# A change to a kernel

A Trainium2 kernel in raw Bass. Each change is traced through the code before it is run; then its result is given, and at the end why.

## The inputs

From the reference program:

~~~python
kernel_name = 'mk_decoder_preln_d2_seqx_r8_7bdd04'
~~~

The reference program's inputs, by name, type and shape:

~~~text
x: float32 [2, 512, 128]
ctx_1024: float32 [2, 154, 128]
L0_attn_w_qkv: float32 [3072, 128]
L0_attn_w_out: float32 [128, 1024]
L0_xattn_Wq: float32 [128, 128]
L0_xattn_bq: float32 [128]
L0_xattn_Wk: float32 [128, 128]
L0_xattn_bk: float32 [128]
L0_xattn_Wv: float32 [128, 128]
L0_xattn_bv: float32 [128]
L0_xattn_Wo: float32 [128, 128]
L0_xattn_bo: float32 [128]
L0_ffn_w_gate: float32 [352, 128]
L0_ffn_w_up: float32 [352, 128]
L0_ffn_w_down: float32 [128, 352]
L1_attn_Wq: float32 [6, 128, 128]
L1_attn_bq: float32 [6, 128]
L1_attn_Wk: float32 [6, 128, 128]
L1_attn_bk: float32 [6, 128]
L1_attn_Wv: float32 [6, 128, 128]
L1_attn_bv: float32 [6, 128]
L1_attn_Wo: float32 [6, 128, 128]
L1_attn_bo: float32 [6, 128]
L1_attn_omega: float32 [6, 8, 8]
L1_attn_g1: float32 [6, 128]
L1_attn_be1: float32 [6, 128]
L1_attn_W1: float32 [6, 128, 512]
L1_attn_bf1: float32 [6, 512]
L1_attn_W2: float32 [6, 512, 128]
L1_attn_bf2: float32 [6, 128]
L1_attn_g2: float32 [6, 128]
L1_attn_be2: float32 [6, 128]
L1_xattn_Wq: float32 [128, 128]
L1_xattn_bq: float32 [128]
L1_xattn_Wk: float32 [128, 128]
L1_xattn_bk: float32 [128]
L1_xattn_Wv: float32 [128, 128]
L1_xattn_bv: float32 [128]
L1_xattn_Wo: float32 [128, 128]
L1_xattn_bo: float32 [128]
L1_ffn_Wqkv: float32 [6, 128, 3072]
L1_ffn_q_scale: float32 [6, 64]
L1_ffn_k_scale: float32 [6, 64]
L1_ffn_Wo: float32 [6, 1024, 128]
L1_ffn_ln_g: float32 [6, 128]
L1_ffn_ln_b: float32 [6, 128]
L1_ffn_W1: float32 [6, 128, 682]
L1_ffn_b1: float32 [6, 682]
L1_ffn_W2: float32 [6, 341, 128]
L1_ffn_b2: float32 [6, 128]
~~~

## The kernel

This version passes the check below. Parts that the changes do not touch are left out, as marked.

~~~python
import math
from contextlib import ExitStack
import concourse.bass as bass
from concourse import mybir
F32 = mybir.dt.float32
BF16 = mybir.dt.bfloat16
I32 = mybir.dt.int32
ALU = mybir.AluOpType
ACT = mybir.ActivationFunctionType
AX = mybir.AxisListType.X
B, T, C = 2, 512, 128
N = B * T
NT = T // 128
S = 154
SH = S // 2
H, D = 16, 64
# ... lines 17 to 23 left out
HS, DS = 16, 8
DFF = 512
LAYERS = 6
# ... lines 27 to 34 left out
    def mark(self, key=None):
        self.n += 1
        if key is not None:
            assert key not in self.seen, key
            self.seen.add(key)
            self.book[key] = self.n
        return self.sem, 1
    def at(self, key):
        return self.sem, self.book.get(key, 1)
def build(nc, A, out, book):
    nc.disable_value_cache = True
    with ExitStack() as c:
# ... lines 47 to 52 left out
        ps = c.enter_context(nc.psum_tensor("ps", [128, 8, 512], F32))
# ... lines 54 to 63 left out
        xn = sb("xn", [128, B, T])
        big = sb("big", [128, 42580])
        class Area:
            def __init__(self, at=0):
                self.at = at
            def __call__(self, *dims):
                n = math.prod(dims)
                v = big[:, self.at:self.at + n]
                self.at += n
                assert self.at <= 42580, self.at
                if len(dims) == 2:
                    return v.rearrange("p (a b) -> p a b", a=dims[0])
                if len(dims) == 3:
                    return v.rearrange("p (a b c) -> p a b c", a=dims[0], b=dims[1])
                return v
        full = [sg(f"full{k}") for k in range(8)]
        free = [sg(f"free{k}") for k in range(8)]
# ... lines 81 to 83 left out
        centred, squared, rooted, normed = sg("centred"), sg("squared"), sg("rooted"), sg("normed")
        x_new = sg("x_new")
        def take(pe, *banks):
            for k in banks:
                t = taken[k]
                if t.n > 0:
                    pe.wait_ge(free[k].sem, t.n)
                t.mark()
# ... lines 92 to 94 left out
        def read(eng, bank, sgn, key):
            eng.wait_ge(*sgn.at(key))
            eng.sem_inc(free[bank].mark()[0], 1)
        def norm_mean_pe(pe, key, b, bank, src, wait=()):
            for w in wait:
                pe.wait_ge(*w)
            take(pe, bank)
            pe.matmul(ps[:, bank, :], mean_m[:, :], src, start=True, stop=True).then_inc(*full[bank].mark((key, b, "mean")))
        def norm_var_pe(pe, key, b, bank):
            pe.wait_ge(*squared.at((key, b)))
            take(pe, bank)
            pe.matmul(ps[:, bank, :], mean_m[:, :], sq[:, b, :], start=True, stop=True).then_inc(*full[bank].mark((key, b, "var")))
        def norm_pe(pe, key, b, bank, src, wait=()):
            norm_mean_pe(pe, key, b, bank, src, wait)
            norm_var_pe(pe, key, b, bank)
        def norm_sub_dve(dve, key, b, bank, src):
            dve.wait_ge(*full[bank].at((key, b, "mean")))
            dve.tensor_tensor(xc[:, b, :], src, ps[:, bank, :], ALU.subtract).then_inc(*centred.mark((key, b)))
            dve.wait_ge(*centred.at((key, b)))
        def norm_mul_dve(dve, key, b, out_=None):
            dve.wait_ge(*rooted.at((key, b)))
            dve.tensor_tensor(xn[:, b, :] if out_ is None else out_, xc[:, b, :], rs[:, b, :], ALU.mult).then_inc(*normed.mark((key, b)))
        def norm_dve(dve, key, b, bank, src, out_=None):
            norm_sub_dve(dve, key, b, bank, src)
            norm_mul_dve(dve, key, b, out_)
        def norm_sq_act(act, key, b, bank):
            act.wait_ge(*centred.at((key, b)))
            act.sem_inc(free[bank].mark()[0], 1)
            act.activation(sq[:, b, :], xc[:, b, :], ACT.Square).then_inc(*squared.mark((key, b)))
        def norm_root_act(act, key, b, bank, eps, scale=1.0):
            act.wait_ge(*full[bank].at((key, b, "var")))
            step(act, act_step, act.activation(rs[:, b, :], ps[:, bank, :], ACT.Ln, bias=eps5[:, eps:eps + 1], scale=scale))
            act.sem_inc(free[bank].mark()[0], 1)
            act.activation(rs[:, b, :], rs[:, b, :], ACT.Exp, scale=-0.5).then_inc(*rooted.mark((key, b)))
        def norm_act(act, key, b, bank, eps, scale=1.0):
# ... lines 130 to 186 left out
        V_BANK, V_PREV, V_LAST = (4, 4, 4, 4, 4, 5, 6, 5), {1: 0, 2: 1, 3: 2, 4: 3, 7: 5}, (4, 6, 7)
# ... lines 188 to 198 left out
        def a_v_pe(pe, key, b, i):
            kv = V_BANK[i]
# ... lines 201 to 204 left out
            hf, t = i // NT, i % NT
# ... lines 206 to 285 left out
        def a_mask_pe(pe, key, b, p, l2):
# ... lines 287 to 294 left out
            else:
                for c_ in range(2):
                    for h in range(2):
                        rows, cs = slice(64 * h, 64 * h + 64), slice(64 * c_, 64 * c_ + 64)
                        pe.matmul(ps[cs, h, 0:4 * KW], identb[rows, rows], band[rows, c_, :], start=True, stop=False,
                                  tile_position=(64 * h, 64 * c_))
# ... lines 301 to 329 left out
        def a_values_pe(pe, key, b, p):
# ... lines 331 to 338 left out
            for j in range(4):
                for c_ in range(2):
                    m = j + 4 * c_
                    vv = V if j % 2 else V2
                    for h in range(2):
                        last = pe.matmul(ps[64 * h:64 * h + 64, 6, 64 * m:64 * m + 64], vv[:, m // 2, 128 * p + 64 * h:128 * p + 64 * h + 64],
                                         PT[:, 2 * (p % 2) + c_, 256 * h + 64 * j:256 * h + 64 * j + 64], start=True, stop=True,
                                         tile_position=(0, 64 * h))
# ... lines 347 to 403 left out
        def a_v_act(act, key, b, i):
            hf, t, kv = i // NT, i % NT, V_BANK[i]
# ... lines 406 to 632 left out
        def v2_sp(sp, key, b, i):
            hf, t = i // NT, i % NT
# ... lines 635 to 639 left out
        def attn_sp(sp, key, b, l2, loads=None):
# ... lines 641 to 663 left out
        cols = lambda b: slice(T * b, T * b + T)
# ... lines 665 to 673 left out
        ctxT = keep(B, S)
        Bw = keep(4, C)
        Bb = keep(4)
        Ew = keep(4, C)
        Eb = keep(4)
        hmask = keep(4)
        rem_in = keep(1)
        ones_m = keep(4, 32)
        ones_r = keep(32)
        sel = keep(4, 128)
# ... lines 684 to 686 left out
        a2 = Area()
        qtB = a2(B, T)
        ktB = a2(B, S)
        vtB = a2(B, 2, C)
        sc_ = a2(TILES, S)
        rem = a2(TILES, S)
        pe_ = a2(TILES, S)
        pr_ = a2(TILES, S)
# ... lines 695 to 705 left out
        qa = a2(1408)
        qu = a2(1408)
# ... lines 708 to 718 stand in the diff
        rd, aT = big[:, 34816:34816 + T], big[:, 34816 + T:34816 + 2 * T]
        q_ready, k_ready, vv_ready = sg("q_ready"), sg("k_ready"), sg("vv_ready")
        picked, b_exp, b_prob, b_turn, b_ctx = sg("picked"), sg("b_exp"), sg("b_prob"), sg("b_turn"), sg("b_ctx")
        b_score, b_top, b_neg, b_inv = sg("b_score"), sg("b_top"), sg("b_neg"), sg("b_inv")
        b_normed = sg("b_normed")
        w_scaled, q4, q4_w, turned4, expg, hgate = sg("w_scaled"), sg("q4"), sg("q4_w"), sg("turned4"), sg("expg"), sg("hgate")
# ... lines 725 to 759 stand in the diff
            pe.matmul(ps[:, bank, :], w, src, start=True, stop=True).then_inc(*full[bank].mark((key, b, "y")))
        def out_dve(dve, key, b, bias, bank):
            dve.wait_ge(*full[bank].at((key, b, "y")))
            dve.scalar_tensor_tensor(x[:, cols(b)], ps[:, bank, :], bias, x[:, cols(b)], ALU.add, ALU.add)\
                .then_inc(*x_new.mark((key, b)))
            read(dve, bank, x_new, (key, b))
        B_SUM, B_DEN, B_Y = (2, 0), (3, 1), (4, 5)
        def b_qkv_pe(pe, b):
            pe.wait_ge(*normed.at(("B1", b)))
            take(pe, 0)
            pe.matmul(ps[:, 0, :], Bw[:, 0, :], xn[:, b, :], start=True, stop=True).then_inc(*full[0].mark(("B", b, "q")))
            take(pe, 1)
            pe.matmul(ps[:, 1, 0:S], Bw[:, 1, :], ctxT[:, b, :], start=True, stop=True).then_inc(*full[1].mark(("B", b, "k")))
            take(pe, 6 + b)
            for hf in range(2):
                last = pe.matmul(ps[0:SH, 6 + b, 128 * hf:128 * hf + 128], ctxT[:, b, SH * hf:SH * hf + SH], Bw[:, 2, :], start=True, stop=True)
            last.then_inc(*full[6 + b].mark(("B", b, "v")))
        def b_score_pe(pe, b):
            pe.wait_ge(*q_ready.at(("B", b)))
            pe.wait_ge(*k_ready.at(("B", b)))
# ... lines 780 to 792 left out
        def b_values_pe(pe, n):
            b, t = n // NT, n % NT
            pe.wait_ge(*b_turn.at(n))
            if t == 0:
                pe.wait_ge(*vv_ready.at(("B", b)))
# ... lines 798 to 1061 left out
        def c_h_dve(dve, b):
            for half in range(2):
# ... lines 1064 to 1068 left out
                dve.tensor_tensor(h_, e_, gate, ALU.mult).then_inc(*h_gated.mark((b, half)))
                dve.wait_ge(*h_gated.at((b, half)))
                for k in gates:
                    dve.sem_inc(free[k].mark()[0], 1)
                for i, k in enumerate(ups):
                    dve.wait_ge(*full[k].at(("C", b, 2 * half + i, 1)))
                dve.tensor_tensor(h_, h_, up, ALU.mult).then_inc(*hgate.mark((b, half)))
                dve.wait_ge(*hgate.at((b, half)))
                for k in ups:
                    dve.sem_inc(free[k].mark()[0], 1)
# ... lines 1079 to 1083 left out
        def c_out_dve(dve, b):
            dve.wait_ge(*full[3].at(("C", b, "y")))
            dve.tensor_tensor(x[:, cols(b)], x[:, cols(b)], ps[:, 3, :], ALU.add).then_inc(*x_new.mark(("C", b)))
            read(dve, 3, x_new, ("C", b))
        def c_dve(dve):
            c_x_dve(dve, 0, lambda: out_dve(dve, "B", 1, Bb[:, 3:4], B_Y[1]))
            norm_dve(dve, "C1", 1, 7, x[:, cols(1)])
# ... lines 1091 to 1096 left out
            norm_sub_dve(dve, "D0", 0, 4, x[:, cols(0)])
            step(dve, dve_step, dve.memset(den_eps, 1e-6))
            dve.wait_ge(d_const, 64)
            d_om_dve(dve, 0)
            c_out_dve(dve, 1)
# ... lines 1102 to 1150 stand in the diff
                for c_ in range(4):
# ... lines 1152 to 1160 stand in the diff
                    last.then_inc(*full[6 + den].mark(("E", b, "o", den)))
                elif den:
                    last.then_inc(*e_used.mark((b, i)))
# ... lines 1164 to 1189 stand in the diff
        def e_act(act):
            for b in range(B):
                act.wait_ge(*full[0].at(("E", b, "max")))
                act.activation(mT, ps[:, 0, :], ACT.Copy, scale=-1.0).then_inc(*e_neg.mark(b))
                read(act, 0, e_neg, b)
                if b == 0:
                    norm_sq_act(act, "E1", 1, 6)
                else:
                    norm_sq_act(act, "F0", 0, 6)
                for i in range(5):
                    if i >= 2:
                        act.wait_ge(*e_used.at((b, i - 2)))
# ... lines 1202 to 1208 stand in the diff
                    if i == 0:
                        if b == 0:
# ... lines 1211 to 1251 stand in the diff
            dve.wait_ge(*normed.at(("F0", 0)))
            shift_dve(dve, 0, (moved, 1))
            f_tab_dve(dve, 0)
            e_divide_dve(dve, 1)
# ... lines 1256 to 1264 stand in the diff
        vv_one = sg("vv_one")
        a4 = Area()
        o = a4(N)
# ... lines 1268 to 1270 left out
        omr = a4(DS)
# ... lines 1272 to 1282 left out
        DW2 = a4(8, C)
# ... lines 1284 to 1286 left out
        VP = HS * (C + DS)
        Qz = Area(10740)(B, 4, T)
# ... lines 1289 to 1296 left out
        rel = Qz
        om_ready, d_q, d_k, d_v, d_sq = sg("om_ready"), sg("d_q"), sg("d_k"), sg("d_v"), sg("d_sq")
        phi, ktok, own_only, state, masked, d_norm = sg("phi"), sg("ktok"), sg("own_only"), sg("state"), sg("masked"), sg("d_norm")
        summed, den_copied = sg("summed"), sg("den_copied")
        affine, relued = sg("affine"), sg("relued")
# ... lines 1302 to 1308 left out
        HALVES = B * LAYERS
# ... lines 1310 to 1351 left out
                          start=False, stop=True, tile_position=(64 * g, 0)).then_inc(*full[k].mark(("D", l, b, "phi", j, g)))
# ... lines 1353 to 1393 left out
        def d_num_pe(pe, l, b, ch):
# ... lines 1395 to 1402 left out
            pe.wait_ge(*masked.at((l, b, ch, 3)))
# ... lines 1404 to 1412 left out
        def d_bias_pe(pe, l, b):
            ff_wait(pe, l)
            pe.wait_ge(*den_copied.at((l, b)))
            pe.matmul(ps[:, 5, 0:2], centre_m[:, :], Db[:, l % 2, 0:6:5], start=True, stop=True).then_inc(*full[5].mark(("D", "bias", l)))
        def d_out_pe(pe, l, c_):
            if B * l + c_ >= 1:
                pe.wait_ge(*rooted.at(("D2", *before(l, c_))))
            else:
                pe.wait_ge(*centred.at(("D0", 1)))
            pe.matmul(ps[:, 4, :], centre_m[:, :], o[:, cols(c_)], start=True, stop=False)
            pe.wait_ge(*wo_centred.at(l))
            pe.wait_ge(*d_norm.at((l, c_)))
            pe.matmul(ps[:, 4, :], DWo[:, l % 2, :], num_a[:, c_, :], start=False, stop=True).then_inc(*full[4].mark(("D", l, c_, "wo")))
        def d_var1_pe(pe, l, c_):
            pe.wait_ge(*squared.at(("D1", l, c_)))
            if c_ == 0:
                pe.wait_ge(*bias_centred.at(l))
            else:
                pe.wait_ge(*den_copied.at((l, c_)))
            pe.matmul(ps[:, 5, :], mean_m[:, :], sq[:, c_, :], start=True, stop=True).then_inc(*full[5].mark(("D1", l, c_, "var")))
        def d_up_pe(pe, l, c_, f_):
            if f_ < 2:
                pe.wait_ge(*affine.at((l, c_)))
            else:
# ... lines 1437 to 1451 stand in the diff
            pe.matmul(ps[:, 4, :], mean_m[:, :], sq[:, c_, :], start=True, stop=True).then_inc(*full[4].mark(("D2", l, c_, "var")))
        def d0_mean_pe(pe):
            pe.wait_ge(*x_new.at(("C", 1)))
            pe.matmul(ps[:, 4, :], mean_m[:, :], x[:, cols(1)], start=True, stop=True).then_inc(*full[4].mark(("D0", 1, "mean")))
# ... lines 1456 to 1461 left out
        def d0_root_act(act):
            act.wait_ge(*full[5].at(("D0", 1, "var")))
            step(act, act_step, act.activation(rs[:, 1, :], ps[:, 5, :], ACT.Ln, bias=eps5[:, 0:1]))
            act.activation(rs[:, 1, :], rs[:, 1, :], ACT.Exp, scale=-0.5).then_inc(*rooted.mark(("D0", 1)))
        def d0_mul_dve(dve):
            norm_mul_dve(dve, "D0", 1, o[:, cols(1)])
            dve.wait_ge(*normed.at(("D0", 1)))
            dve.sem_inc(o_ready, 1)
        def d_pe_half(pe, h):
# ... lines 1471 to 1473 left out
            if tl:
                d_out_pe(pe, *tl)
            else:
                d0_mean_pe(pe)
# ... lines 1478 to 1485 stand in the diff
                d_phi_pe(pe, *hd, 0)
                d_kt_pe(pe, *hd)
            if not tl:
                d0_var_pe(pe)
            if tl:
                d_up_pe(pe, *tl, 0)
# ... lines 1492 to 1499 stand in the diff
            if hd:
                d_state_pe(pe, *hd)
                d_scores_pe(pe, *hd, 1)
            if tl:
                d_down_pe(pe, *tl, hd)
            if hd:
# ... lines 1506 to 1513 stand in the diff
                d_scores_pe(pe, *hd, 3)
                d_num_pe(pe, *hd, 2)
                d_den_pe(pe, *hd)
# ... lines 1517 to 1527 stand in the diff
                act.activation(dsq[:, b, j, :], dq[:, b, j, :], ACT.Square).then_inc(*d_sq.mark((l, b, j)))
        def d_kf_act(act, l, b):
            for g in range(2):
                k = phi_bank[1][g]
                act.wait_ge(*full[k].at(("D", l, b, "phi", 1, g)))
                act.activation(Kf[b][:, g, :], ps[:, k, :], ACT.Exp, bias=eps5[:, 2:3]).then_inc(*phi.mark((l, b, 1, g)))
        def d_qz_act(act, l, b, g, odd):
# ... lines 1535 to 1537 left out
            ins = act.activation(Qz[:, b, 2 * g + odd, :], ps[:, k, :], ACT.Exp, bias=eps5[:, 4 + odd:5 + odd])
            if odd:
                ins.then_inc(*phi.mark((l, b, 0, g)))
        def d_kt_act(act, l, b):
            for g in range(2):
                act.wait_ge(*full[6 + g].at(("D", l, b, "kt", g)))
                act.activation(Kt[:, 3 * b:3 * b + 3, 128 * g:128 * g + 128], ps[:, 6 + g, 0:384].rearrange("p (a c) -> p a c", a=3),
                               ACT.Copy).then_inc(*ktok.mark((l, b, g)))
        def d_den_act(act, l, b):
            act.wait_ge(*full[5].at(("D", l, b, "den")))
            act.activation(recd[:, b, :], ps[:, 5, :], ACT.Ln, bias=den_eps).then_inc(*den_copied.mark((l, b)))
            act.wait_ge(*den_copied.at((l, b)))
            act.activation(recd[:, b, :], recd[:, b, :], ACT.Exp, scale=-1.0).then_inc(*d_inverted.mark((l, b)))
        def d_sq_norm_act(act, key, l, c_):
            act.wait_ge(*centred.at((key, l, c_)))
            act.activation(sq[:, c_, :], xc[:, c_, :], ACT.Square).then_inc(*squared.mark((key, l, c_)))
        def d_rsqrt_act(act, key, l, c_, bank):
            act.wait_ge(*full[bank].at((key, l, c_, "var")))
            step(act, act_step, act.activation(rs[:, c_, :], ps[:, bank, :], ACT.Ln, bias=eps5[:, 0:1]))
            act.activation(rs[:, c_, :], rs[:, c_, :], ACT.Exp, scale=-0.5).then_inc(*rooted.mark((key, l, c_)))
        def d_h1_act(act, l, c_):
            ff_wait(act, l)
            act.wait_ge(*normed.at(("D1", l, c_)))
            act.activation(h1[:, c_, :], xn[:, c_, :], ACT.Identity, bias=Db[:, l % 2, 2:3], scale=Db[:, l % 2, 1:2]).then_inc(*affine.mark((l, c_)))
        def d_o_act(act, l, c_):
            act.wait_ge(*normed.at(("D2", l, c_)))
            act.activation(o[:, cols(c_)], xn[:, c_, :], ACT.Identity, bias=Db[:, l % 2, 4:5], scale=Db[:, l % 2, 3:4]).then_inc(o_ready, 1)
        def d_relu_act(act, l, c_, f_):
            k = 4 + f_ % 2
            act.wait_ge(*full[k].at(("D", l, c_, "f", f_)))
            act.activation(rel[:, c_, f_, :], ps[:, k, :], ACT.Relu, bias=Db[:, l % 2, 6 + f_:7 + f_]).then_inc(*relued.mark((l, c_, f_)))
        def d_act_half(act, h):
# ... lines 1570 to 1572 left out
            if tl:
                d_sq_norm_act(act, "D1", *tl)
# ... lines 1575 to 1577 left out
                d_kf_act(act, *hd)
            if tl:
# ... lines 1580 to 1587 stand in the diff
                d_qz_act(act, *hd, 0, 1)
                d_qz_act(act, *hd, 1, 0)
# ... lines 1590 to 1592 left out
            if tl:
                d_relu_act(act, *tl, 0)
# ... lines 1595 to 1617 stand in the diff
                dve.tensor_scalar(dq[:, b, j, :], ps[:, qk_bank[j], :], DS ** -0.25, Dqk[:, 2 + j:3 + j], ALU.mult, ALU.add).then_inc(*done.mark((l, b)))
        def d_v_dve(dve, l, b):
            dve.wait_ge(d_zero, 16 * B * NT)
            dve.wait_ge(*full[2].at(("D", l, b, "v")))
            dve.tensor_tensor(Vz[:, NT * b:NT * b + NT, :].rearrange("p t (h w) -> p t h w", h=HS)[:, :, :, 0:DS],
                              ps[:, 2, :].rearrange("p (t h d) -> p t h d", t=NT, d=DS),
                              bv.rearrange("p (h d) -> p h d", d=DS).unsqueeze(1).to_broadcast([128, NT, HS, DS]),
                              ALU.add).then_inc(*d_v.mark((l, b)))
        def d_scan_dve(dve, l, b, g):
# ... lines 1627 to 1629 left out
            step(dve, dve_step, dve.tensor_tensor_scan(dsq[:, b, 1 - g, :], Kf[b][:, g, :], Kf[b][:, g, :], 0.0, ALU.add, ALU.max))
        def d_sum_dve(dve, l, b, g):
            dve.wait_ge(*q_full.at((l, b, g)))
            ins = dve.tensor_tensor(dsq[:, b, 1 - g, :], dsq[:, b, 1 - g, :], Qf[:, b, g, :], ALU.mult)
            if g == 1:
                ins.then_inc(*summed.mark((l, b)))
        def d_state_dve(dve, l, b):
            dve.wait_ge(*full[7].at(("D", l, b, "st")))
            dve.tensor_tensor(st[:, 3 * b:3 * b + 3, :].rearrange("p c (g d) -> p (c g) d", g=2), ps[:, 7, 0:384].rearrange("p (c d) -> p c d", d=64),
                              own.unsqueeze(1).to_broadcast([128, 6, 64]), ALU.mult).then_inc(*own_only.mark((l, b)))
            dve.wait_ge(*own_only.at((l, b)))
            dve.sem_inc(state.mark((l, b, 0))[0], 1)
            for ch in range(1, 3):
                dve.tensor_tensor(st[:, 3 * b + ch, :], st[:, 3 * b + ch - 1, :], st[:, 3 * b + ch, :], ALU.add).then_inc(*state.mark((l, b, ch)))
                dve.wait_ge(*state.at((l, b, ch)))
        def d_mask_dve(dve, l, b, ch):
# ... lines 1646 to 1649 left out
            for r in range(4):
                dve.wait_ge(*full[r].at(("D", l, b, ch, r)))
                dve.tensor_tensor(sT[:, ch % 2, r, :].rearrange("p (g i) -> p g i", g=4), ps[:, r, :].rearrange("p (g i) -> p g i", g=4),
                                  tri.unsqueeze(1).to_broadcast([128, 4, 128]), ALU.mult).then_inc(*masked.mark((l, b, ch, r)))
        def d_a_dve(dve, l, c_):
            dve.wait_ge(*full[6].at(("D", l, c_, "num", NT - 1)))
            dve.wait_ge(*d_inverted.at((l, c_)))
            dve.tensor_tensor(num_a[:, c_, :], ps[:, 6, :], recd[:, c_, :], ALU.mult).then_inc(*d_norm.mark((l, c_)))
        def d_centre_dve(dve, key, l, c_, bank, done, w):
            dve.wait_ge(*full[bank].at(("D", l, c_, done)))
            dve.tensor_scalar(xc[:, c_, :], ps[:, bank, :], Dbc[:, l % 2, w:w + 1], None, ALU.add).then_inc(*centred.mark((key, l, c_)))
        def d_wo_dve(dve, l):
# ... lines 1662 to 1665 left out
            step(dve, dve_step, dve.tensor_scalar(Dmean, Dmean, 1.0 / C, None, ALU.mult))
            dve.tensor_scalar(Wl, Wl, Dmean[:, 4:5], None, ALU.subtract).then_inc(*wo_centred.mark(l))
            dve.tensor_tensor(W2l, W2l, Dmean[:, 0:4].unsqueeze(2).to_broadcast([128, 4, C]), ALU.subtract).then_inc(*w2_centred.mark(l))
        def d_bias_dve(dve, l):
            dve.wait_ge(*full[5].at(("D", "bias", l)))
            dve.tensor_copy(Dbc[:, l % 2, :], ps[:, 5, 0:2]).then_inc(*bias_centred.mark(l))
            dve.wait_ge(*bias_centred.at(l))
        def d_om_dve(dve, l):
# ... lines 1674 to 1676 left out
            step(dve, dve_step, dve.tensor_scalar(Dqk[:, 2:4], Dqk[:, 0:2], DS ** -0.25, None, ALU.mult))
            dve.tensor_tensor(Om.rearrange("p (a d) -> p a d", d=DS), OmS.rearrange("p (a d) -> p a d", d=DS),
                              omr.unsqueeze(1).to_broadcast([128, 2 * HS, DS]), ALU.mult).then_inc(*om_ready.mark(l))
        def d_scale_norm_dve(dve, key, l, c_):
            dve.wait_ge(*rooted.at((key, l, c_)))
            dve.tensor_tensor(xn[:, c_, :], xc[:, c_, :], rs[:, c_, :], ALU.mult).then_inc(*normed.mark((key, l, c_)))
        def d_sum_x_dve(dve, b):
            o_wait(dve, LAYERS, b)
            dve.tensor_tensor(x[:, cols(b)], x[:, cols(b)], o[:, cols(b)], ALU.add).then_inc(*x_new.mark(("D", b)))
        def d_dve_half(dve, h):
            hd, tl = head_of(h), tail_of(h)
            if tl:
# ... lines 1689 to 1698 stand in the diff
                d_centre_dve(dve, "D1", *tl, 4, "wo", 0)
            if not tl:
                norm_sub_dve(dve, "D0", 1, 4, x[:, cols(1)])
            if hd:
                d_v_dve(dve, *hd)
                if hd[1] == 0:
                    d_wo_dve(dve, hd[0])
# ... lines 1706 to 1713 stand in the diff
                if not tl:
                    d0_mul_dve(dve)
# ... lines 1716 to 1718 left out
                d_sum_dve(dve, *hd, 1)
            if tl:
# ... lines 1721 to 1728 stand in the diff
                d_mask_dve(dve, *hd, 3)
                if hd[1] == 1 and hd[0] + 1 < LAYERS:
                    d_om_dve(dve, hd[0] + 1)
        def d_pool(pool):
            for h in range(HALVES):
                l, b = head_of(h)
# ... lines 1735 to 1744 stand in the diff
            rows = slice(128 * l, 128 * l + 128)
            for dst, src in ((Dw.rearrange("p a b -> p (a b)"), A["D_w"][rows, 0:3 * C]), (Dqk[:, 0:2], A["D_qk"][rows, :]), (omr, A["D_om"][rows, :]),
                             (bv, A["D_bv"][rows, :])):
                sp.dma_start(dst, src).then_inc(qkv_in, 16)
        def ff_weights_d(sp, l):
            rows, i = slice(128 * l, 128 * l + 128), l % 2
            for dst, src in ((DWo[:, i, :], A["D_w"][rows, 3 * C:4 * C]), (Db[:, i, :], A["D_b"][rows, :]), (DW1[:, i, :], A["D_w1"][rows, :]),
                             (DW2[:, 4 * i:4 * i + 4, :].rearrange("p a b -> p (a b)"), A["D_w2"][rows, :])):
                sp.dma_start(dst, src).then_inc(ff_in[i], 16)
        def d_sp(sp):
            sp.wait_ge(*x_new.at(("A", 1)))
            for n in range(B * NT):
                sp.dma_start(Vz[:, n, :], A["zero"]).then_inc(d_zero, 16)
            sp.wait_ge(*x_new.at(("B", 1)))
# ... lines 1759 to 1765 left out
            for l in range(LAYERS - 1):
# ... lines 1767 to 1869 left out
        def f_tab_act(act, l, i):
            act.wait_ge(scl_in, 16 * (l + 1))
            act.wait_ge(*k_part.at((("F", l - 1), B - 1, NP - 1, 1)))
            for j in (2 * i, 2 * i + 1):
                ins = act.activation(tab[:, j, :], tab0[:, j, :], ACT.Copy, scale=scl[:, i:i + 1])
# ... lines 1875 to 1904 left out
            dve.tensor_tensor(x[:, cols(1)], ps[:, 6, :], frs, ALU.mult).then_inc(*normed.mark(("F0", 1)))
# ... lines 1906 to 1924 left out
        def f_tab_dve(dve, l):
            dve.wait_ge(scl_in, 16 * (l + 1))
            dve.wait_ge(f_const, 80)
            for j in range(4):
                ins = dve.tensor_scalar(tab[:, j, :], tab0[:, j, :], scl[:, j // 2:j // 2 + 1], None, ALU.mult)
# ... lines 1930 to 2074 left out
def more(a, f, np):
# ... lines 2076 to 2083 left out
    a["ones_m"] = np.tile(np.arange(32) // DS == np.arange(4)[:, None], (128, 1, 1)).astype(np.float32)
# ... lines 2085 to 2087 left out
    for j, n in enumerate(("gate", "up")):
        for ch in range(3):
            part = f("L0_ffn_w_" + n)[128 * ch:128 * ch + 128]
# ... lines 2091 to 2096 left out
    rows = lambda v: v.reshape(-1, v.shape[-1])
# ... lines 2098 to 2118 left out
    def parts(v):
# ... lines 2120 to 2130 left out
def kernel(**inp):
# ... lines 2132 to 2150 left out
    part = np.arange(128) % 32 // 8
# ... lines 2152 to 2183 left out
~~~

## The check

Each version is built for the chip and then run in the instruction-level simulator with its race detector on. The run must end, and the outputs must be finite and agree with the reference within bounds. A version can fail by a data race, a semaphore race, a deadlock, NaN or inf, wrong values, a read of memory that it has not written, or a refusal by the build. The simulator fills memory that was never written with NaN and refuses most reads of bytes that still belong to an earlier tile.

## Change 1, to the kernel above

~~~diff
--- before.py
+++ after.py
@@ -708,11 +708,12 @@
         qb = a2(2, 88)
         eg = a2(NT, I0)
         a3 = Area(24576)
-        qt = a3(T)
-        kt = a3(S)
-        VE = a3(4, 160)
-        VR = a3(4, 32)
-        KB = a3(4, S)
+        a5 = Area(4096)
+        qtE = [a(T) for a in (a3, a5)]
+        ktE = [a(S) for a in (a3, a5)]
+        VE = [a(4, 160) for a in (a3, a5)]
+        VR = [a(4, 32) for a in (a3, a5)]
+        KB = [a(4, S) for a in (a3, a5)]
         PT_ = a3(8, T)
         mx = a3(NT, 128)
         mT = a3(T)
@@ -725,35 +726,37 @@
         h_gated, sil_step, pool_step = sg("h_gated"), sg("sil_step"), sg("pool_step")
         kb_ready, e_max, e_neg, e_exp, e_used = sg("kb_ready"), sg("e_max"), sg("e_neg"), sg("e_exp"), sg("e_used")
         e_inv, e_norm = sg("e_inv"), sg("e_norm")
-        def qkv_pe(pe, key, b, w):
-            pe.wait_ge(*normed.at((key + "1", b)))
-            take(pe, 0)
-            pe.matmul(ps[:, 0, :], w[:, 0, :], xn[:, b, :], start=True, stop=True).then_inc(*full[0].mark((key, b, "q")))
+        def e_kv_pe(pe, b):
             take(pe, 1)
-            pe.matmul(ps[:, 1, 0:S], w[:, 1, :], ctxT[:, b, :], start=True, stop=True).then_inc(*full[1].mark((key, b, "k")))
+            pe.matmul(ps[:, 1, 0:S], Ew[:, 1, :], ctxT[:, b, :], start=True, stop=True).then_inc(*full[1].mark(("E", b, "k")))
+            pe.matmul(ps[:, 1, 256:384], ctxT[:, b, 0:128], Ew[:, 2, :], start=True, stop=True)
+            for i in range(4):
+                last = pe.matmul(ps[32 * i:32 * i + 32, 1, 384:512], ctxT[:, b, S - 32:S], Ew[:, 2, :],
+                                 start=True, stop=True, tile_position=(0, 32 * i))
+            last.then_inc(*full[1].mark(("E", b, "v")))
+        def e_q_pe(pe, b):
+            pe.wait_ge(*normed.at(("E1", b)))
             take(pe, 2)
-            pe.matmul(ps[:, 2, 0:128], ctxT[:, b, 0:128], w[:, 2, :], start=True, stop=True)
-            for i in range(4):
-                last = pe.matmul(ps[32 * i:32 * i + 32, 2, 128:256], ctxT[:, b, S - 32:S], w[:, 2, :],
-                                 start=True, stop=True, tile_position=(0, 32 * i))
-            last.then_inc(*full[2].mark((key, b, "v")))
-        def qkv_act(act, key, b, bias):
-            act.wait_ge(*full[0].at((key, b, "q")))
-            act.activation(qt, ps[:, 0, :], ACT.Identity, bias=bias[:, 0:1]).then_inc(*q_ready.mark((key, b)))
-            read(act, 0, q_ready, (key, b))
-            act.wait_ge(*full[1].at((key, b, "k")))
-            act.activation(kt, ps[:, 1, 0:S], ACT.Identity, bias=bias[:, 1:2]).then_inc(*k_ready.mark((key, b)))
-            read(act, 1, k_ready, (key, b))
-            act.wait_ge(*full[2].at((key, b, "v")))
-            act.activation(VE.rearrange("p c (i w) -> p c i w", w=40)[:, :, :, 0:DS],
-                           ps[:, 2, 0:128].rearrange("p (c i d) -> p c i d", c=4, i=4), ACT.Copy)
+            pe.matmul(ps[:, 2, :], Ew[:, 0, :], xn[:, b, :], start=True, stop=True).then_inc(*full[2].mark(("E", b, "q")))
+        def e_k_act(act, b):
+            act.wait_ge(*full[1].at(("E", b, "k")))
+            act.activation(ktE[b], ps[:, 1, 0:S], ACT.Identity, bias=Eb[:, 1:2]).then_inc(*k_ready.mark(("E", b)))
+        def e_q_act(act, b):
+            act.wait_ge(*full[2].at(("E", b, "q")))
+            act.activation(qtE[b], ps[:, 2, :], ACT.Identity, bias=Eb[:, 0:1]).then_inc(*q_ready.mark(("E", b)))
+            read(act, 2, q_ready, ("E", b))
+        def e_v_act(act, b):
+            act.wait_ge(*vv_one.at(("zero", b)))
+            act.wait_ge(*full[1].at(("E", b, "v")))
+            act.activation(VE[b].rearrange("p c (i w) -> p c i w", w=40)[:, :, :, 0:DS],
+                           ps[:, 1, 256:384].rearrange("p (c i d) -> p c i d", c=4, i=4), ACT.Copy)
             for i in range(4):
                 rows = slice(32 * i, 32 * i + 32)
-                ins = act.activation(VR[rows, :, DS * i:DS * i + DS],
-                                     ps[rows, 2, 128:256].rearrange("p (c w) -> p c w", c=4)[:, :, DS * i:DS * i + DS],
+                ins = act.activation(VR[b][rows, :, DS * i:DS * i + DS],
+                                     ps[rows, 1, 384:512].rearrange("p (c w) -> p c w", c=4)[:, :, DS * i:DS * i + DS],
                                      ACT.Copy, scale=rem_in[rows, 0:1])
-            ins.then_inc(*vv_ready.mark((key, b)))
-            read(act, 2, vv_ready, (key, b))
+            ins.then_inc(*vv_ready.mark(("E", b)))
+            read(act, 1, vv_ready, ("E", b))
         def out_pe(pe, key, b, w, src, wait, bank):
             pe.wait_ge(*wait)
             take(pe, bank)
@@ -1102,49 +1105,53 @@
             norm_mul_dve(dve, "D0", 0, o[:, cols(0)])
             dve.wait_ge(*normed.at(("D0", 0)))
             dve.sem_inc(o_ready, 1)
-        E_OUT = (3, 5)
-        def e_max_pe(pe, b):
+        E_OUT = (5, 5)
+        def e_max_pe(pe, b, u):
+            t, j, hf = u // 4, u // 2 % 2, u % 2
+            if u == 0:
+                pe.wait_ge(*q_ready.at(("E", b)))
+                pe.wait_ge(*kb_ready.at(b))
+            if u < 2:
+                take(pe, 2 * hf, 2 * hf + 1)
+            else:
+                pe.wait_ge(*e_max.at((b, u - 2)))
+            for r in (2 * hf, 2 * hf + 1):
+                rows = slice(32 * r, 32 * r + 32)
+                last = pe.matmul(ps[:, r, 0:2 * S], qtE[b][rows, 128 * t:128 * t + 128],
+                                 KB[b][rows, 2 * j:2 * j + 2, :].rearrange("p a b -> p (a b)"),
+                                 start=True, stop=True, tile_position=(32 * r, 0))
+            last.then_inc(*full[2 * hf + 1].mark(("E", b, "u", u)))
+        def e_turn_pe(pe, b):
             for t in range(NT):
-                if (b, t) == (1, 1):
-                    e_y_pe(pe, 0)
-                for j in range(2):
-                    for r in range(4):
-                        take(pe, 4 * j + r)
-                    for r in range(4):
-                        rows = slice(32 * r, 32 * r + 32)
-                        last = pe.matmul(ps[:, 4 * j + r, 0:2 * S], qt[rows, 128 * t:128 * t + 128],
-                                         KB[rows, 2 * j:2 * j + 2, :].rearrange("p a b -> p (a b)"),
-                                         start=True, stop=True, tile_position=(32 * r, 0))
-                    last.then_inc(*full[4 * j + 3].mark(("E", b, t, j)))
-            for t in range(NT):
-                pe.wait_ge(*e_max.at((b, t, 1)))
+                pe.wait_ge(*e_max.at((b, 4 * t + 3)))
                 if t == 0:
                     take(pe, 0)
                 last = pe.transpose(ps[:, 0, 128 * t:128 * t + 128], mx[:, t, :], ident[:, :])
             last.then_inc(*full[0].mark(("E", b, "max")))
-        def e_bank(i, c_):
-            return (1 + 4 * i + c_) % 6
+        def e_bank(b, i, c_):
+            return (1 + 4 * i + c_ + (2 if b == 0 and i >= 3 else 0)) % 6
         def e_score_pe(pe, b, i):
             for c_ in range(4):
-                take(pe, e_bank(i, c_))
+                take(pe, e_bank(b, i, c_))
             for add in range(2):
                 if add and i == 0:
                     pe.wait_ge(*e_neg.at(b))
-                mov = mT if add else qt
+                mov = mT if add else qtE[b]
                 for part in range(1 if i < 4 else 4):
                     for c_ in range(4):
-                        rows, k = slice(32 * c_, 32 * c_ + 32), e_bank(i, c_)
+                        rows, k = slice(32 * c_, 32 * c_ + 32), e_bank(b, i, c_)
                         if i < 4:
-                            w = sel[rows, i, :] if add else KB[rows, i, 0:128]
+                            w = sel[rows, i, :] if add else KB[b][rows, i, 0:128]
                             last = pe.matmul(ps[:, k, :], w, mov[rows, :], start=not add, stop=bool(add), tile_position=(32 * c_, 0))
                         else:
-                            w = sel[rows, part, 0:32] if add else KB[rows, part, S - 32:S]
+                            w = sel[rows, part, 0:32] if add else KB[b][rows, part, S - 32:S]
                             last = pe.matmul(ps[32 * part:32 * part + 32, k, :], w, mov[rows, :], start=not add, stop=bool(add),
                                              tile_position=(32 * c_, 32 * part))
                         if add and part == (0 if i < 4 else 3):
                             last.then_inc(*full[k].mark(("E", b, "s", i, c_)))
         def e_out_pe(pe, b, i):
             if i == 0:
+                pe.wait_ge(*vv_ready.at(("E", b)))
                 take(pe, 6)
                 take(pe, 7)
             for den in range(2):
@@ -1152,9 +1159,9 @@
                     if not den:
                         pe.wait_ge(*e_exp.at((b, i, c_)))
                     if i < 4:
-                        w = ones_m[:, i, :] if den else VE[:, c_, 32 * i:32 * i + 32]
+                        w = ones_m[:, i, :] if den else VE[b][:, c_, 32 * i:32 * i + 32]
                     else:
-                        w = ones_r if den else VR[:, c_, :]
+                        w = ones_r if den else VR[b][:, c_, :]
                     last = pe.matmul(ps[32 * c_:32 * c_ + 32, 6 + den, :], w, PT_[:, 4 * (i % 2) + c_, :],
                                      start=i == 0, stop=i == 4, tile_position=(0, 32 * c_))
                 if i == 4:
@@ -1164,26 +1171,33 @@
         def e_y_pe(pe, b):
             out_pe(pe, "E", b, Ew[:, 3, :], aT, b_ctx.at(("E", b)), E_OUT[b])
         def e_pe(pe):
-            for b in range(B):
-                pe.wait_ge(*q_ready.at(("E", b)))
-                pe.wait_ge(*kb_ready.at(b))
-                e_max_pe(pe, b)
-                if b == 0:
-                    norm_mean_pe(pe, "E1", 1, 6, x[:, cols(1)], (x_new.at(("D", 1)),))
-                else:
-                    norm_mean_pe(pe, "F0", 0, 6, x[:, cols(0)], (x_new.at(("E", 0)),))
-                pe.wait_ge(*vv_ready.at(("E", b)))
-                e_score_pe(pe, b, 0)
-                if b == 0:
-                    norm_var_pe(pe, "E1", 1, 7)
-                else:
-                    norm_var_pe(pe, "F0", 0, 7)
-                for i in range(5):
-                    if i < 4:
-                        e_score_pe(pe, b, i + 1)
-                    e_out_pe(pe, b, i)
-                if b == 0:
-                    qkv_pe(pe, "E", 1, Ew)
+            e_turn_pe(pe, 0)
+            norm_mean_pe(pe, "E1", 1, 6, x[:, cols(1)], (x_new.at(("D", 1)),))
+            e_score_pe(pe, 0, 0)
+            norm_var_pe(pe, "E1", 1, 7)
+            e_score_pe(pe, 0, 1)
+            e_out_pe(pe, 0, 0)
+            e_score_pe(pe, 0, 2)
+            e_out_pe(pe, 0, 1)
+            e_kv_pe(pe, 1)
+            e_q_pe(pe, 1)
+            e_score_pe(pe, 0, 3)
+            e_out_pe(pe, 0, 2)
+            e_score_pe(pe, 0, 4)
+            e_out_pe(pe, 0, 3)
+            e_out_pe(pe, 0, 4)
+            for u in range(4 * NT):
+                if u == 8:
+                    e_y_pe(pe, 0)
+                e_max_pe(pe, 1, u)
+            e_turn_pe(pe, 1)
+            norm_mean_pe(pe, "F0", 0, 6, x[:, cols(0)], (x_new.at(("E", 0)),))
+            e_score_pe(pe, 1, 0)
+            norm_var_pe(pe, "F0", 0, 7)
+            for i in range(5):
+                if i < 4:
+                    e_score_pe(pe, 1, i + 1)
+                e_out_pe(pe, 1, i)
         def e_bias_act(act, b):
             act.wait_ge(*e_norm.at(b))
             act.activation(aT, aT, ACT.Identity, bias=Eb[:, 2:3]).then_inc(*b_ctx.mark(("E", b)))
@@ -1202,7 +1216,7 @@
                     elif b > 0 and i == 0:
                         act.wait_ge(*full[7].at(("E", b - 1, "o", 1)))
                     for c_ in range(4):
-                        k = e_bank(i, c_)
+                        k = e_bank(b, i, c_)
                         act.wait_ge(*full[k].at(("E", b, "s", i, c_)))
                         act.activation(PT_[:, 4 * (i % 2) + c_, :], ps[:, k, :], ACT.Exp, scale=DS ** -0.5).then_inc(*e_exp.mark((b, i, c_)))
                         read(act, k, e_exp, (b, i, c_))
@@ -1211,41 +1225,42 @@
                             norm_root_act(act, "E1", 1, 7, 0)
                         else:
                             norm_root_act(act, "F0", 0, 7, 0)
+                    if (b, i) == (0, 2):
+                        e_k_act(act, 1)
+                        e_q_act(act, 1)
+                        e_v_act(act, 1)
                 act.wait_ge(*full[7].at(("E", b, "o", 1)))
                 step(act, act_step, act.activation(rd, ps[:, 7, :], ACT.Ln))
                 act.sem_inc(free[7].mark()[0], 1)
                 act.activation(rd, rd, ACT.Exp, scale=-1.0).then_inc(*e_inv.mark(b))
                 if b == 0:
-                    qkv_act(act, "E", 1, Eb)
                     e_bias_act(act, 0)
         def e_kb_dve(dve, b):
             dve.wait_ge(*k_ready.at(("E", b)))
-            dve.tensor_tensor(KB, kt.unsqueeze(1).to_broadcast([128, 4, S]), hmask.unsqueeze(2).to_broadcast([128, 4, S]), ALU.mult)\
+            dve.tensor_tensor(KB[b], ktE[b].unsqueeze(1).to_broadcast([128, 4, S]), hmask.unsqueeze(2).to_broadcast([128, 4, S]), ALU.mult)\
                 .then_inc(*kb_ready.mark(b))
-        def e_max_dve(dve, b):
-            for t in range(NT):
-                for j in range(2):
-                    dve.wait_ge(*full[4 * j + 3].at(("E", b, t, j)))
-                    dve.tensor_reduce(mx[:, t, :].rearrange("p (r i) -> p r i", r=4)[:, :, 2 * j:2 * j + 2],
-                                      ps[:, 4 * j:4 * j + 4, 0:2 * S].rearrange("p r (i k) -> p r i k", i=2), AX, ALU.max)\
-                        .then_inc(*e_max.mark((b, t, j)))
-                    dve.wait_ge(*e_max.at((b, t, j)))
-                    for r in range(4):
-                        dve.sem_inc(free[4 * j + r].mark()[0], 1)
-                if (b, t) == (1, 0):
-                    out_dve(dve, "E", 0, Eb[:, 3:4], E_OUT[0])
+        def e_max_dve(dve, b, u):
+            t, j, hf = u // 4, u // 2 % 2, u % 2
+            dve.wait_ge(*full[2 * hf + 1].at(("E", b, "u", u)))
+            dve.tensor_reduce(mx[:, t, :].rearrange("p (r i) -> p r i", r=4)[:, 2 * hf:2 * hf + 2, 2 * j:2 * j + 2],
+                              ps[:, 2 * hf:2 * hf + 2, 0:2 * S].rearrange("p r (i k) -> p r i k", i=2), AX, ALU.max).then_inc(*e_max.mark((b, u)))
+            if u >= 4 * NT - 2:
+                for r in (2 * hf, 2 * hf + 1):
+                    read(dve, r, e_max, (b, u))
         def e_divide_dve(dve, b):
             dve.wait_ge(*e_inv.at(b))
             dve.wait_ge(*full[6].at(("E", b, "o", 0)))
             dve.tensor_tensor(aT, ps[:, 6, :], rd, ALU.mult).then_inc(*e_norm.mark(b))
             read(dve, 6, e_norm, b)
         def e_dve(dve):
-            dve.wait_ge(*vv_one.at("zero"))
-            e_max_dve(dve, 0)
             norm_dve(dve, "E1", 1, 6, x[:, cols(1)])
-            e_divide_dve(dve, 0)
             e_kb_dve(dve, 1)
-            e_max_dve(dve, 1)
+            for u in range(4 * NT):
+                if u == 4:
+                    e_divide_dve(dve, 0)
+                if u == 10:
+                    out_dve(dve, "E", 0, Eb[:, 3:4], E_OUT[0])
+                e_max_dve(dve, 1, u)
             norm_sub_dve(dve, "F0", 0, 6, x[:, cols(0)])
             aside_dve(dve, 0)
             norm_mul_dve(dve, "F0", 0, x[:, cols(0)])
@@ -1256,9 +1271,11 @@
         def e_pool(pool):
             pool.wait_ge(*x_new.at(("D", 0)))
             pool.memset(mx, 0.0)
-            pool.memset(VE, 0.0)
-            pool.memset(VR, 0.0).then_inc(*vv_one.mark("zero"))
+            pool.memset(VE[0], 0.0)
+            pool.memset(VR[0], 0.0).then_inc(*vv_one.mark(("zero", 0)))
             pool.wait_ge(*x_new.at(("D", 1)))
+            pool.memset(VE[1], 0.0)
+            pool.memset(VR[1], 0.0).then_inc(*vv_one.mark(("zero", 1)))
             step(pool, pool_step, pool.memset(xsh[64:128, :, 0:1], 0.0))
             pool.memset(P, 0.0)
             pool.memset(V2, 0.0).then_inc(*zeroed.mark("F"))
@@ -1437,15 +1454,18 @@
                 pe.wait_ge(*relued.at((l, c_, f_ - 2)))
             k = 4 + f_ % 2
             pe.matmul(ps[:, k, :], DW1[:, l % 2, 128 * f_:128 * f_ + 128], h1[:, c_, :], start=True, stop=True).then_inc(*full[k].mark(("D", l, c_, "f", f_)))
-        def d_down_pe(pe, l, c_, nxt):
+        def d_down_part_pe(pe, l, c_, f_):
+            pe.wait_ge(*relued.at((l, c_, f_)))
+            last = pe.matmul(ps[:, 7, :], DW2[:, 4 * (l % 2) + f_, :], rel[:, c_, f_, :], start=False, stop=f_ == 3)
+            if f_ == 3:
+                last.then_inc(*full[7].mark(("D", l, c_, "f2")))
+        def d_down_pe(pe, l, c_, nxt, parts=range(4)):
             if nxt:
                 pe.wait_ge(*own_only.at(nxt))
             pe.matmul(ps[:, 7, :], centre_m[:, :], h1[:, c_, :], start=True, stop=False)
             pe.wait_ge(*w2_centred.at(l))
-            for f_ in range(4):
-                pe.wait_ge(*relued.at((l, c_, f_)))
-                last = pe.matmul(ps[:, 7, :], DW2[:, 4 * (l % 2) + f_, :], rel[:, c_, f_, :], start=False, stop=f_ == 3)
-            last.then_inc(*full[7].mark(("D", l, c_, "f2")))
+            for f_ in parts:
+                d_down_part_pe(pe, l, c_, f_)
         def d_var2_pe(pe, l, c_):
             pe.wait_ge(*squared.at(("D2", l, c_)))
             pe.wait_ge(*relued.at((l, c_, 2)))
@@ -1478,8 +1498,6 @@
             if hd:
                 d_v_pe(pe, *hd)
                 d_phi_pe(pe, *hd, 1)
-            else:
-                norm_mean_pe(pe, "E1", 0, 0, x[:, cols(0)], (x_new.at(("D", 0)),))
             if tl:
                 d_var1_pe(pe, *tl)
             if hd:
@@ -1492,8 +1510,6 @@
                 d_up_pe(pe, *tl, 1)
             if hd:
                 d_scores_pe(pe, *hd, 0)
-            else:
-                norm_var_pe(pe, "E1", 0, 0)
             if tl:
                 d_up_pe(pe, *tl, 2)
                 d_up_pe(pe, *tl, 3)
@@ -1506,8 +1522,6 @@
                 d_num_pe(pe, *hd, 0)
                 d_scores_pe(pe, *hd, 2)
                 d_num_pe(pe, *hd, 1)
-            else:
-                qkv_pe(pe, "E", 0, Ew)
             if tl:
                 d_var2_pe(pe, *tl)
             if hd:
@@ -1517,11 +1531,35 @@
                 d_num_pe(pe, *hd, 3)
                 if hd[1] == 0:
                     d_bias_pe(pe, *hd)
+        def d_last_pe(pe, l, c_):
+            norm_mean_pe(pe, "E1", 0, 0, x[:, cols(0)], (x_new.at(("D", 0)),))
+            e_kv_pe(pe, 0)
+            d_out_pe(pe, l, c_)
+            norm_var_pe(pe, "E1", 0, 0)
+            d_var1_pe(pe, l, c_)
+            e_q_pe(pe, 0)
+            e_max_pe(pe, 0, 0)
+            e_max_pe(pe, 0, 1)
+            for f_ in range(4):
+                d_up_pe(pe, l, c_, f_)
+                if f_ > 0:
+                    e_max_pe(pe, 0, 1 + f_)
+            e_max_pe(pe, 0, 5)
+            d_down_pe(pe, l, c_, None, range(1))
+            for f_ in range(1, 4):
+                e_max_pe(pe, 0, 5 + f_)
+                d_down_part_pe(pe, l, c_, f_)
+            for u in range(9, 13):
+                e_max_pe(pe, 0, u)
+            d_var2_pe(pe, l, c_)
+            for u in range(13, 16):
+                e_max_pe(pe, 0, u)
         def d_pe(pe):
             pe.wait_ge(d_const, 64)
             take(pe, *range(8))
-            for h in range(HALVES + 1):
+            for h in range(HALVES):
                 d_pe_half(pe, h)
+            d_last_pe(pe, LAYERS - 1, B - 1)
         def d_sq_act(act, l, b):
             for j, done in ((1, d_k), (0, d_q)):
                 act.wait_ge(*done.at((l, b)))
@@ -1580,8 +1618,6 @@
                 d_rsqrt_act(act, "D1", *tl, 5)
             if hd:
                 d_qz_act(act, *hd, 0, 0)
-            else:
-                norm_sq_act(act, "E1", 0, 0)
             if tl:
                 d_h1_act(act, *tl)
             if hd:
@@ -1595,23 +1631,33 @@
                 d_relu_act(act, *tl, 1)
             if hd:
                 d_kt_act(act, *hd)
-            else:
-                norm_root_act(act, "E1", 0, 0, 0)
             if tl:
                 d_relu_act(act, *tl, 2)
                 d_relu_act(act, *tl, 3)
-            if not hd:
-                act.wait_ge(*vv_one.at("zero"))
-                qkv_act(act, "E", 0, Eb)
             if tl:
                 d_sq_norm_act(act, "D2", *tl)
                 d_rsqrt_act(act, "D2", *tl, 4)
                 d_o_act(act, *tl)
             if hd:
                 d_den_act(act, *hd)
+        def d_last_act(act, l, c_):
+            norm_sq_act(act, "E1", 0, 0)
+            e_k_act(act, 0)
+            d_sq_norm_act(act, "D1", l, c_)
+            norm_root_act(act, "E1", 0, 0, 0)
+            d_rsqrt_act(act, "D1", l, c_, 5)
+            e_q_act(act, 0)
+            d_h1_act(act, l, c_)
+            for f_ in range(4):
+                d_relu_act(act, l, c_, f_)
+            e_v_act(act, 0)
+            d_sq_norm_act(act, "D2", l, c_)
+            d_rsqrt_act(act, "D2", l, c_, 4)
+            d_o_act(act, l, c_)
         def d_act(act):
-            for h in range(HALVES + 1):
+            for h in range(HALVES):
                 d_act_half(act, h)
+            d_last_act(act, LAYERS - 1, B - 1)
         def d_qk_dve(dve, l, b):
             for j, done in ((1, d_k), (0, d_q)):
                 dve.wait_ge(*full[qk_bank[j]].at(("D", l, b, "qk", j)))
@@ -1689,10 +1735,6 @@
                 d_a_dve(dve, *tl)
             if hd:
                 d_qk_dve(dve, *hd)
-            else:
-                for k in range(4):
-                    dve.sem_inc(free[k].mark()[0], 1)
-                d_sum_x_dve(dve, 0)
             if tl:
                 if tl[1] == 0:
                     d_bias_dve(dve, tl[0])
@@ -1706,8 +1748,6 @@
                 d_scan_dve(dve, *hd, 0)
             if tl:
                 d_scale_norm_dve(dve, "D1", *tl)
-            if not hd:
-                norm_dve(dve, "E1", 0, 0, x[:, cols(0)])
             if hd:
                 d_scan_dve(dve, *hd, 1)
                 d_mask_dve(dve, *hd, 0)
@@ -1721,8 +1761,6 @@
                 d_centre_dve(dve, "D2", *tl, 7, "f2", 1)
             if hd:
                 d_mask_dve(dve, *hd, 2)
-            else:
-                e_kb_dve(dve, 0)
             if tl:
                 d_scale_norm_dve(dve, "D2", *tl)
             if hd:
@@ -1735,10 +1773,29 @@
                 for g in range(2):
                     pool.wait_ge(*phi.at((l, b, 0, g)))
                     pool.tensor_tensor(Qf[:, b, g, :], Qz[:, b, 2 * g, :], Qz[:, b, 2 * g + 1, :], ALU.add).then_inc(*q_full.mark((l, b, g)))
+        def d_last_dve(dve, l, c_):
+            d_sum_x_dve(dve, 0)
+            dve.wait_ge(*masked.at((l, c_, NT - 1, 3)))
+            for k in range(4):
+                dve.sem_inc(free[k].mark()[0], 1)
+            d_a_dve(dve, l, c_)
+            norm_sub_dve(dve, "E1", 0, 0, x[:, cols(0)])
+            d_centre_dve(dve, "D1", l, c_, 4, "wo", 0)
+            e_kb_dve(dve, 0)
+            norm_mul_dve(dve, "E1", 0)
+            d_scale_norm_dve(dve, "D1", l, c_)
+            dve.wait_ge(*vv_one.at(("zero", 0)))
+            for u in range(10):
+                e_max_dve(dve, 0, u)
+            d_centre_dve(dve, "D2", l, c_, 7, "f2", 1)
+            for u in range(10, 16):
+                e_max_dve(dve, 0, u)
+            d_scale_norm_dve(dve, "D2", l, c_)
+            d_sum_x_dve(dve, 1)
         def d_dve(dve):
-            for h in range(HALVES + 1):
+            for h in range(HALVES):
                 d_dve_half(dve, h)
-            d_sum_x_dve(dve, 1)
+            d_last_dve(dve, LAYERS - 1, B - 1)
             for k in range(4, 8):
                 dve.sem_inc(free[k].mark()[0], 1)
         def qkv_weights(sp, l):
~~~

### Trace

1. Hunks in order.
 - Allocation: `qt`, `kt`, `VE`, `VR`, `KB` become pairs, b=0 from `a3` at 24576 and b=1 from `a5` at 4096.
 - `qkv_pe`/`qkv_act` split into `e_kv_pe`, `e_q_pe`, `e_k_act`, `e_q_act`, `e_v_act`. k and v now share bank 1, q moves to bank 2.
 - `e_max_pe` becomes per-unit u in 0..15 over banks 0-3; `E_OUT` becomes (5, 5); `e_bank` takes b.
 - `e_out_pe` waits `vv_ready`; `e_pe` is reordered.
 - `e_act`, `e_kb_dve`, `e_max_dve`, `e_dve` and `e_pool` follow, the last with two zero keys.
 - `d_down_pe` is split in parts.
 - The last half of D is cut out of the `d_*_half` functions and rewritten as `d_last_pe`, `d_last_act`, `d_last_dve`.

2. Allocation sums. b=0: qtE 24576-25088, ktE to 25242, VE to 25882, VR to 26010, KB to 26626, then `PT_` to 30722, `mx` to 31234, `mT` to 31746. These are the old offsets. b=1: qtE 4096-4608, ktE to 4762, VE to 5402, VR to 5530, KB to 6146. `rd` at 34816 is clear of both. D's buffers near 4096 stand partly in left-out lines. The memsets of `VE[1]`, `VR[1]` follow `pool.wait_ge(*x_new.at(("D", 1)))`, D's last sum, so D's tail is over by then. F's layout is not printed and stays open.

3. Who zeroes VE before ACT fills it? `e_v_act` waits `vv_one.at(("zero", b))`, and `e_pool` marks that key on the `VR[b]` memset. The VE memset precedes it on Pool, and each core serves its own partitions in order. That closes for both b.

4. `take` and frees. `take` waits `free[k].sem` for `t.n`, the number of earlier takes of bank k, then marks. So each take needs one free for every earlier take. Entering D, `take(pe, *range(8))` takes every bank once. Call the takes of bank k through that one X. Then the next take waits for X frees, and the printed D code gives the X-th one by `for k in range(4): dve.sem_inc(free[k].mark()[0], 1)` in `d_last_dve`, after `masked` of chunk 3. Banks 0-3 have no D reader after that mask, since the numerators read `sT` and write bank 6.

5. Bank 0 in `d_last_pe`. `norm_mean_pe(... "E1", 0, 0 ...)` takes at X. `norm_sq_act` frees (X+1). `norm_var_pe` takes at X+1. `norm_root_act` frees (X+2). `e_max_pe(pe, 0, 0)` takes at X+2. Both ACT lines stand early in `d_last_act`, so bank 0 works.

6. Bank 2: `e_q_pe` takes at X. `e_q_act` frees through `read(act, 2, q_ready, ...)`, before `d_h1_act`. The take at u=1 waits X+1 and is met. Bank 3 at u=1 waits only for DVE's free. Both work.

7. Bank 1: `e_kv_pe(pe, 0)` takes at X. Which line gives free X+1? `e_k_act` reads bank 1 but has no `read` call. The only release is `read(act, 1, vv_ready, ("E", b))` at the end of `e_v_act`. The next take of bank 1 is in `e_max_pe(pe, 0, 0)`: u=0, hf=0, `take(pe, 2 * hf, 2 * hf + 1)` = `take(pe, 0, 1)`, waiting `free[1]` at X+1. So PE at u=0 depends on `e_v_act(act, 0)`.

8. Where does ACT place it? `d_last_act` runs `norm_sq_act`, `e_k_act`, `d_sq_norm_act`, `norm_root_act`, `d_rsqrt_act`, `e_q_act`, `d_h1_act`, then `for f_ in range(4): d_relu_act(...)`, and only then `e_v_act(act, 0)`. `d_relu_act` with f_=0 waits `full[4].at(("D", l, c_, "f", 0))`, which `d_up_pe(pe, l, c_, 0)` increments. On PE that call stands after `e_max_pe(pe, 0, 0)` and `e_max_pe(pe, 0, 1)`.

9. Does PE get that far, and can the wait be met another way? `q_ready` and `kb_ready` first: DVE does `d_sum_x_dve`, frees, `d_a_dve`, `norm_sub_dve`, `d_centre_dve` (from `d_out_pe`), `e_kb_dve` (from `e_k_act`), `norm_mul_dve` (rooted after `norm_var_pe`); PE then issues `e_q_pe` and ACT answers with `q_ready`. So PE reaches `take(pe, 0, 1)`, passes bank 0 and stops on bank 1. ACT finishes `d_h1_act` and stops at relu 0. DVE enters `e_max_dve(dve, 0, 0)` and waits for `full[1]` of u=0, which PE has not issued. Pool has marked its zero and then waits for `x_new` of ("D", 1), the last line of `d_last_dve`. None of the printed functions running there gives another free of bank 1. A surplus free from earlier phases would save it, but the book of takes and frees pairs one to one in every printed user; the left-out users cannot be counted here. The cycle is PE(`free[1]`) → ACT(`e_v_act` behind relu 0) → PE(`d_up_pe` behind u=0). Each engine holds its own program order at a semaphore wait, and the TensorE page of the Trainium skill limits its reordering to LDWEIGHTS pulled ahead, with matmuls in program order. Nothing breaks the cycle.

10. A separate place: the k matmul increments `full[1]`, and PE goes on writing columns 256-511 of bank 1 while `e_k_act` may read columns 0-153. The PSUM page of the Trainium skill says two engines on one bank and quadrant collide even at disjoint columns. Is it met here? For b=0 the read stands behind `norm_sq_act`, which needs the mean matmul, a DVE subtraction and a square; the five small matmuls follow the k matmul directly. No semaphore orders them, so the hazard is possible but is unlikely to overlap in time, and the bytes are disjoint.

11. Later banks, briefly. `e_bank(0, 3, c_)` gives 3, 4, 5, 0 and `e_bank(0, 4, c_)` gives 1, 2, 3, 4. The e_kv/e_q takes of 1 and 2 for b=1 are released by ACT after i=2, before the scores of i=4 need them, and PE has issued everything ACT needs by then. No cycle there.

12. Split of `d_down_pe`: relued f_=0 opens the group in bank 7, parts 1-3 add, and stop is at f_=3. Units between them write banks 0-3 only, so the accumulation in bank 7 holds.

13. Weighing: the cycle on bank 1 in step 9 holds on every schedule and is met at the first unit of E's maxima. The bank sharing in step 10 comes slightly earlier but only as a possibility. The forecast is a hang, with PE waiting on `free[1]` and ACT on the first relu of D's last tail.

Verdict before the run: it deadlocks (chance of passing: 4 in 100).

### Result

The version failed with a data race.

~~~text
PsumBankConflict: PSUM bank conflict (core 0): Activation READ(ps) and the earlier PE WRITE(ps) both use PSUM bank 1, partitions 0-31, and nothing orders them: the earlier instruction is PE instruction #2761 and engine Activation is only synchronized with PE instructions through #2760.
Prior Instruction I-4780 :  PE Matmult out=[dt.float32@ps_set+768:[[4096, 128], [1, 128]]] in=[dt.float32@fix_set+1080:[[3400, 128], [1, 128]], dt.float32@fix_set:[[3400, 128], [1, 128]]] start_tensor_calc=True stop_tensor_calc=True tile_size=(128, 128) tile_position=(0, 0) 
Current Instruction I-14195 : ACT Activation wait:S[full1]>=110 out=[dt.float32@big_set+25088:[[42580, 128], [1, 154]]] in=[dt.float32@ps_set+512:[[4096, 128], [1, 154]], dt.float32@fix_set+1337:[[3400, 128], [1, 1]], 1, 0] func=ActivationFunctionType.Identity  update:S[k_ready]++1
~~~

## Trying a fix

Step 10: `e_k_act` for b=0 waits only for `full[1]` 110, PE #2760, the k product; #2761 writes v at ps+768, bank 1. The read needs the v count. Steps 7-9's cycle remains: `e_v_act` must precede the relus. `d_a_dve` returns before `d_sum_x_dve`, likely guarding Pool's memsets.

~~~diff
--- before.py
+++ after.py
@@ -740,5 +740,5 @@
             pe.matmul(ps[:, 2, :], Ew[:, 0, :], xn[:, b, :], start=True, stop=True).then_inc(*full[2].mark(("E", b, "q")))
         def e_k_act(act, b):
-            act.wait_ge(*full[1].at(("E", b, "k")))
+            act.wait_ge(*full[1].at(("E", b, "v")))
             act.activation(ktE[b], ps[:, 1, 0:S], ACT.Identity, bias=Eb[:, 1:2]).then_inc(*k_ready.mark(("E", b)))
         def e_q_act(act, b):
@@ -1648,8 +1648,8 @@
             d_rsqrt_act(act, "D1", l, c_, 5)
             e_q_act(act, 0)
+            e_v_act(act, 0)
             d_h1_act(act, l, c_)
             for f_ in range(4):
                 d_relu_act(act, l, c_, f_)
-            e_v_act(act, 0)
             d_sq_norm_act(act, "D2", l, c_)
             d_rsqrt_act(act, "D2", l, c_, 4)
@@ -1775,9 +1775,9 @@
                     pool.tensor_tensor(Qf[:, b, g, :], Qz[:, b, 2 * g, :], Qz[:, b, 2 * g + 1, :], ALU.add).then_inc(*q_full.mark((l, b, g)))
         def d_last_dve(dve, l, c_):
+            d_a_dve(dve, l, c_)
             d_sum_x_dve(dve, 0)
             dve.wait_ge(*masked.at((l, c_, NT - 1, 3)))
             for k in range(4):
                 dve.sem_inc(free[k].mark()[0], 1)
-            d_a_dve(dve, l, c_)
             norm_sub_dve(dve, "E1", 0, 0, x[:, cols(0)])
             d_centre_dve(dve, "D1", l, c_, 4, "wo", 0)
~~~

For both b the k read now follows every write of bank 1 by `e_kv_pe`, and bank 1 is freed before relu 0, so PE can pass u=0. Pool's zeroing needs only `x_new` of ("D", 0), so the earlier `e_v_act` closes no new cycle. The DVE order puts Pool behind D's last numerators, as before the change. Unprinted layouts near 4096, F's early loads above all, remain the main risk. Chance of passing: 70 in 100.

The patched version failed with a data race.

~~~text
RaceCondition: Serialization hazard (Pool instruction with Q7 core 4 writing SBUF partitions 64-79 then Pool instruction with Q7 core 0 writing SBUF partitions 64-79): the earlier instruction is Pool instruction #108 and engine Pool is only synchronized with Pool instructions through #106 when the current instruction issues; two Q7 cores both reading, or both writing, the same 16 SBUF partitions at the same time can corrupt data and hang the Pool engine (seen on trn2 hardware). Make the Pool engine wait for the earlier instruction's completion before it issues the current one.
Earlier instruction:
I-21701 :  PL Memset out=[dt.float32@big_set+5402:[[42580, 128], [1, 128]]] mode=Const constant=0  update:S[vv_one]++1
Current instruction:
I-21702 :  PL Memset out=[dt.float32@xsh_set+65536:[[1024, 64], [512, 2]]] mode=Const constant=0  update:S[pool_step]++1
~~~

### A second try, on top of the first

The run stops elsewhere: no conflict on bank 1 is reported and the build ends no longer at `e_k_act`, so the first fault is gone and one it hid now shows. Pool #108 is `pool.memset(VR[1], 0.0)`, over 128 partitions, core 4 writing 64-79. The next memset, of `xsh[64:128, :, 0:1]`, starts at partition 64, so core 0 writes 64-79. Pool is synchronized only through #106, the `VR[0]` memset, by way of the `vv_one` wait in `d_last_dve` and `x_new` of ("D", 1). The change set it off by placing the two b=1 memsets after that wait. Step 3 looked at each core's own order only. A repair can make Pool wait for #108: its `vv_one` mark exists already, and a wait there keeps the order of the memsets.

~~~diff
--- before.py
+++ after.py
@@ -1277,4 +1277,5 @@
             pool.memset(VE[1], 0.0)
             pool.memset(VR[1], 0.0).then_inc(*vv_one.mark(("zero", 1)))
+            pool.wait_ge(*vv_one.at(("zero", 1)))
             step(pool, pool_step, pool.memset(xsh[64:128, :, 0:1], 0.0))
             pool.memset(P, 0.0)
~~~

The wait takes the count of the `VR[1]` memset, which no other engine has to release, so it cannot close a cycle, and it orders core 4's write before core 0's. The `VE[1]` memset precedes it in every core. The later memsets of `P` and `V2` stand behind `step`, as before the change. What remains is F's unprinted layout against the b=1 buffers at 4096 to 6146, which neither run has cleared for certain. Chance of passing: 77 in 100.

The patched version passed the check.

The run passed, so both reported faults are gone; the patched version was not run on a chip. The two waits cure them. Moving `d_a_dve` first guesses at left-out layouts, gives up the early sum of x and orders more than either message asked. "the build ends no longer at `e_k_act`" is wrong: the check's run ended there. The "k" increment has no printed waiter left.

## Why change 1 failed

The rule comes from the message and the PSUM page of the Trainium skill: two engines on one PSUM bank and 32-partition quadrant need an order, whichever columns they touch. The old kernel was protected by separate banks: v went to bank 2 with its own increment, so no v matmul wrote the bank that ACT read for k.

The second run adds a rule for Pool: cores are counted from the operand's start partition, so two memsets in which different cores write the same 16 partitions need a completion wait, direct or through another engine, or an explicit drain between them. Before the change, ACT waited for the `VR` memset's mark ahead of `d_o_act`, and so ahead of the `x_new` that Pool awaits before `xsh`.

On a chip the PSUM page names a real collision with wrong reads, but only on overlap in time. Behind `norm_sq_act` the read may come late, so harm is not settled (not run).

The trace in hindsight. Step 10 reached the right pair and then misjudged it. It said "the hazard is possible but is unlikely to overlap in time, and the bytes are disjoint". Guessed timing orders nothing, and the same step had cited the page that makes disjoint columns irrelevant. The mean matmul behind `norm_sq_act` precedes `e_kv_pe`, so it orders no v matmul.

Step 13 then ranked the hang first, though it admitted that the bank sharing comes earlier: `e_k_act` runs before the PE take at u=0.

The cycle of steps 7 to 9 follows from the printed lines if the left-out takes and frees pair one to one, but no run shows it. The patched version lacks it: `e_v_act(act, 0)` stands directly after `e_q_act(act, 0)`, ahead of the relus.

Step 3 closed Pool's zeroing with "each core serves its own partitions in order". That covers the two memsets of one b, which start at the same partition, but the step did not follow the b=1 pair to the `xsh` memset after it.

Step 12 is also wrong in one point: the `centre_m` matmul with `start=True` opens the bank 7 group, not the part f_=0. Its conclusion that the accumulation holds is not affected.

To carry over. When two results are moved into one PSUM bank, check that each read is ordered against every write to that bank and quadrant by another engine, not just the write to its own columns; an unordered pair counts as a failure of this check even where timing makes overlap unlikely. When a Pool instruction is added or moved, check whether a neighbour with another start partition reaches the same 16 partitions through another core.
